# Handshakes for the output buffer and the FFN hidden buffer in a hand-synchronised attention + FFN kernel

A Trainium2 kernel in raw Bass, reviewed for correctness before it was run.

## The reference

~~~python
import numpy as np
import jax
import jax.numpy as jnp
def _softmax(x, axis=-1):
    return jax.nn.softmax(x, axis=axis)
def _gelu(x):
    return jax.nn.gelu(x, approximate=True)
def _silu(x):
    return jax.nn.silu(x)
def _sigmoid(x):
    return jax.nn.sigmoid(x)
def _layernorm(x, axis=-1, eps=1e-05):
    m = jnp.mean(x, axis=axis, keepdims=True)
    v = jnp.var(x, axis=axis, keepdims=True)
    return (x - m) / jnp.sqrt(v + eps)
def _scatter_add(tgt, idx, src, axis=0):
    return tgt.at[idx].add(src)
def _segment_sum(src, seg, n):
    return jax.ops.segment_sum(src, seg, n)
kernel_name = 'mk_sandwich_d1_jaxref_r8_c92947'
def setup_inputs(seed: int=0):
    np.random.seed(seed)
    _w = jnp.asarray
    def _L0_attn_setup():
        import jax, jax.numpy as jnp
        import numpy as np
        import math
        B, T, D = (4, 512, 256)
        H = 16
        HD = D // H
        L = 64
        K_TOP = 4
        key = jax.random.key(seed)
        ks = jax.random.split(key, 10)
        lim = 1.0 / math.sqrt(D)
        u = lambda k, shape: jax.random.uniform(k, shape, jnp.float32, -lim, lim)
        return {'hidden_states': jax.random.normal(ks[0], (B, T, D), jnp.float32), 'Wq': u(ks[1], (D, D)), 'bq': u(ks[2], (D,)), 'Wk': u(ks[3], (D, D)), 'bk': u(ks[4], (D,)), 'Wv': u(ks[5], (D, D)), 'bv': u(ks[6], (D,)), 'Wo': u(ks[7], (D, D)), 'bo': u(ks[8], (D,)), 'latent_keys': jax.random.normal(ks[9], (L, D), jnp.float32) * 0.1}
    _L0_attn_in = _L0_attn_setup()
    def _L0_ffn_setup():
        import jax, jax.numpy as jnp
        import numpy as np
        HIDDEN = 256
        INTER = 688
        LUT_SIZE = 16
        def _ghost_linear(x, idx, lut):
            w = lut[idx]
            return jnp.einsum('bsh,oh->bso', x, w)
        key = jax.random.key(seed)
        k_x, k_lut, k_g, k_u, k_d = jax.random.split(key, 5)
        x = jax.random.normal(k_x, (2, 512, HIDDEN), dtype=jnp.float32)
        lut = jax.random.normal(k_lut, (LUT_SIZE,), dtype=jnp.float32) * 0.02
        gate_idx = jax.random.randint(k_g, (INTER, HIDDEN), 0, LUT_SIZE, dtype=jnp.int32)
        up_idx = jax.random.randint(k_u, (INTER, HIDDEN), 0, LUT_SIZE, dtype=jnp.int32)
        down_idx = jax.random.randint(k_d, (HIDDEN, INTER), 0, LUT_SIZE, dtype=jnp.int32)
        return {'x': x, 'lut': lut, 'gate_idx': gate_idx, 'up_idx': up_idx, 'down_idx': down_idx}
    _L0_ffn_in = _L0_ffn_setup()
    _d = {'L0_attn_hidden_states': _L0_attn_in['hidden_states'], 'L0_attn_Wq': _L0_attn_in['Wq'], 'L0_attn_bq': _L0_attn_in['bq'], 'L0_attn_Wk': _L0_attn_in['Wk'], 'L0_attn_bk': _L0_attn_in['bk'], 'L0_attn_Wv': _L0_attn_in['Wv'], 'L0_attn_bv': _L0_attn_in['bv'], 'L0_attn_Wo': _L0_attn_in['Wo'], 'L0_attn_bo': _L0_attn_in['bo'], 'L0_attn_latent_keys': _L0_attn_in['latent_keys'], 'L0_ffn_lut': _L0_ffn_in['lut'], 'L0_ffn_gate_idx': _L0_ffn_in['gate_idx'], 'L0_ffn_up_idx': _L0_ffn_in['up_idx'], 'L0_ffn_down_idx': _L0_ffn_in['down_idx']}
    _x0 = _d['L0_attn_hidden_states']
    _d['L0_attn_hidden_states'] = jax.random.normal(jax.random.fold_in(jax.random.key(seed), 1), (1, 2048, 256), dtype=_x0.dtype)
    del _x0
    return _d
def reference(L0_attn_hidden_states, L0_attn_Wq, L0_attn_bq, L0_attn_Wk, L0_attn_bk, L0_attn_Wv, L0_attn_bv, L0_attn_Wo, L0_attn_bo, L0_attn_latent_keys, L0_ffn_lut, L0_ffn_gate_idx, L0_ffn_up_idx, L0_ffn_down_idx):
    def _L0_attn_ref(hidden_states, Wq, bq, Wk, bk, Wv, bv, Wo, bo, latent_keys):
        import jax, jax.numpy as jnp
        import numpy as np
        import math
        B, T, D = (4, 512, 256)
        H = 16
        HD = D // H
        L = 64
        K_TOP = 4
        b, t, d = hidden_states.shape
        Q = (hidden_states @ Wq.T + bq).reshape(b, t, H, HD).transpose(0, 2, 1, 3)
        K = (hidden_states @ Wk.T + bk).reshape(b, t, H, HD).transpose(0, 2, 1, 3)
        V = (hidden_states @ Wv.T + bv).reshape(b, t, H, HD).transpose(0, 2, 1, 3)
        latent = latent_keys.reshape(L, H, HD)
        attn_logits = jnp.einsum('bhtd,lhd->bhtl', Q, latent) / math.sqrt(HD)
        topk_logits, topk_idx = jax.lax.top_k(attn_logits, K_TOP)
        attn_weights = jax.nn.softmax(topk_logits, axis=-1)
        latent_h = latent.transpose(1, 0, 2)
        selected = latent_h[jnp.arange(H)[None, :, None, None], topk_idx]
        weighted = jnp.einsum('bhtk,bhtkd->bhtd', attn_weights, selected)
        attn_output = (weighted + V).transpose(0, 2, 1, 3).reshape(b, t, d)
        return attn_output @ Wo.T + bo
    def _L0_ffn_ref(x, lut, gate_idx, up_idx, down_idx):
        import jax, jax.numpy as jnp
        import numpy as np
        HIDDEN = 256
        INTER = 688
        LUT_SIZE = 16
        def _ghost_linear(x, idx, lut):
            w = lut[idx]
            return jnp.einsum('bsh,oh->bso', x, w)
        gate = _ghost_linear(x, gate_idx, lut)
        up = _ghost_linear(x, up_idx, lut)
        h = jax.nn.silu(gate) * up
        return _ghost_linear(h, down_idx, lut)
    x = L0_attn_hidden_states
    x = x + _layernorm(_L0_attn_ref(_layernorm(x, axis=-1), L0_attn_Wq, L0_attn_bq, L0_attn_Wk, L0_attn_bk, L0_attn_Wv, L0_attn_bv, L0_attn_Wo, L0_attn_bo, L0_attn_latent_keys), axis=-1)
    x = x + _layernorm(_L0_ffn_ref(_layernorm(x, axis=-1), L0_ffn_lut, L0_ffn_gate_idx, L0_ffn_up_idx, L0_ffn_down_idx), axis=-1)
    return x
_drawn_inputs = setup_inputs
def setup_inputs(seed=0):
    import zlib
    import numpy as np
    out = dict(_drawn_inputs(seed))
    spreads = {}
    factors = {'L0_attn_bq': 2.692}
    for name, (base, spread) in spreads.items():
        noise = np.random.default_rng([zlib.crc32(name.encode()), seed]).standard_normal(out[name].shape)
        drawn = base * np.exp(spread * noise) if base else spread * noise
        out[name] = jnp.asarray(drawn.astype(out[name].dtype))
    for name, factor in factors.items():
        out[name] = (out[name] * factor).astype(out[name].dtype)
    return out
~~~

## The kernel before

This version passed the check below.

~~~python
from contextlib import ExitStack
import concourse.bass as bass
from concourse import mybir
F32 = mybir.dt.float32
F32R = mybir.dt.float32r
I32 = mybir.dt.int32
ALU = mybir.AluOpType
ACT = mybir.ActivationFunctionType
AX_X = mybir.AxisListType.X
P = 128
T = 2048
D = 256
H = 16
HD = D // H
L = 64
K_TOP = 4
INTER = 688
LUT = 16
EPS = 1e-5
KC = D // P
NT = 2
G = T // (NT * P)
GT = NT * P
HC = H // KC
J = H * L // P
LROW = L + K_TOP
FC = INTER // P
TAIL = INTER - FC * P
TU = 64
NC = FC + 1
GUW = FC * 2 * P + P
WALL = KC * GUW + NC * D
SENTINEL = 3.0e38
MARK = -3.0e38
PIECES = [(i * GUW // 4, GUW // 4) for i in range(4 * KC)] + [(KC * GUW + i * NC * D // 4, NC * D // 4) for i in range(4)]
PW = max(w for _, w in PIECES)
def build(nc, x_d, wq_d, bq_d, wv_d, bv_d, wo_d, bo_d, lat_d, latT_d, lut_d, gi_d, ui_d, di_d, out_d):
    ctx = ExitStack()
    with ctx:
        def sb(name, shape, dt=F32):
            return ctx.enter_context(nc.sbuf_tensor(name, shape, dt))
        def sem(name):
            return ctx.enter_context(nc.semaphore(name))
        x = sb("x", [P, G * NT, D])
        ident = sb("ident", [P, P])
        half = sb("half", [P, NT])
        eps = sb("eps", [P, NT])
        minus = sb("minus", [P, NT])
        spare = sb("spare", [P, 1])
        ones = sb("ones", [1, P], F32R)
        pT = sb("pT", [P, J, GT])
        w32 = pT[:, 0:3 * KC, :].rearrange("p (i c) n -> p i c n", c=KC)
        whi = sb("whi", [P, 3, KC, D], F32R)
        wlo = sb("wlo", [P, 3, KC, D], F32R)
        bqv = sb("bqv", [P, 2, KC])
        bo32 = sb("bo32", [1, D])
        bohi = sb("bohi", [1, D], F32R)
        bolo = sb("bolo", [1, D], F32R)
        late = sb("late", [P, 2 * NT, D])
        dn, y = late[:, 0:NT, :], late[:, NT:2 * NT, :]
        lb32 = late[:, :, :].rearrange("p (c t) d -> p c (t d)", c=KC)
        lbhi = sb("lbhi", [P, KC, HC * L], F32R)
        lblo = sb("lblo", [P, KC, HC * L], F32R)
        lw = sb("lw", [P, J, 2 * HD])
        lut = sb("lut", [P, LUT])
        dlut = sb("dlut", [P, LUT // 2])
        idx = sb("idx", [P, WALL], I32)
        bits = sb("bits", [P, 4, PW], I32)
        cand = sb("cand", [P, LUT // 2, PW])
        fhi = sb("fhi", [P, WALL], F32R)
        flo = sb("flo", [P, WALL], F32R)
        KINDS = ("x", "a", "r", "d")
        st = {k: sb(f"st_{k}", [P, NT, 6]) for k in KINDS}
        mv = {k: sb(f"mv_{k}", [P, NT, 2]) for k in KINDS}
        ve = {k: sb(f"ve_{k}", [P, NT]) for k in KINDS}
        rstd = {k: sb(f"rstd_{k}", [P, NT]) for k in KINDS}
        mr = {k: sb(f"mr_{k}", [P, NT]) for k in KINDS}
        nb = {k: sb(f"nb_{k}", [P, NT]) for k in KINDS}
        xn = sb("xn", [P, NT, D])
        xThi = sb("xThi", [P, KC, GT], F32R)
        xTlo = sb("xTlo", [P, KC, GT], F32R)
        qhi = sb("qhi", [P, KC, GT], F32R)
        qlo = sb("qlo", [P, KC, GT], F32R)
        lg = [sb(f"lg{t}", [P, H, LROW]) for t in range(NT)]
        rep = [sb(f"rep{t}", [P, H, LROW]) for t in range(NT)]
        m8 = [sb(f"m8_{t}", [P, H, 8]) for t in range(NT)]
        e4 = [sb(f"e4_{t}", [P, H, K_TOP]) for t in range(NT)]
        w4 = [sb(f"w4_{t}", [P, H, K_TOP]) for t in range(NT)]
        s4 = [sb(f"s4_{t}", [P, H]) for t in range(NT)]
        r4 = [sb(f"r4_{t}", [P, H]) for t in range(NT)]
        pr = [sb(f"pr{t}", [P, H, L]) for t in range(NT)]
        mk = [sb(f"mk{t}", [P, H, L]) for t in range(NT)]
        ahi = sb("ahi", [P, KC, GT], F32R)
        alo = sb("alo", [P, KC, GT], F32R)
        an = sb("an", [P, NT, D])
        x2 = sb("x2", [P, NT, D])
        rn = sb("rn", [P, NT, D])
        rThi = sb("rThi", [P, KC, GT], F32R)
        rTlo = sb("rTlo", [P, KC, GT], F32R)
        th = sb("th", [P, 2, GT])
        ga = sb("ga", [P, 2, GT])
        h32 = sb("h32", [P, 2, GT])
        hhi = sb("hhi", [P, NC, GT], F32R)
        hlo = sb("hlo", [P, NC, GT], F32R)
        LP = [ctx.enter_context(nc.psum_tensor(f"LP{t}", [P, H * L], F32)) for t in range(NT)]
        GU = [ctx.enter_context(nc.psum_tensor(f"GU{i}", [P, 2, GT], F32)) for i in range(2)]
        X = ctx.enter_context(nc.psum_tensor("X", [P, KC, GT], F32))
        Y = ctx.enter_context(nc.psum_tensor("Y", [P, NT, D], F32))
        s_x0 = sem("x_first_loaded")
        s_xr = sem("x_rest_loaded")
        s_w = sem("attn_weights_loaded")
        s_lb = sem("latent_blocks_loaded")
        s_i = sem("indices_loaded")
        s_pad = sem("pads_cleared")
        s_cst = sem("constants_made")
        s_whi = sem("weights_hi_made")
        s_wlo = sem("weights_lo_made")
        s_dl = sem("lut_steps_made")
        s_bit = sem("index_bits_made")
        s_cand = sem("lut_candidates_made")
        s_sel = sem("lut_selected")
        s_sel_step = sem("lut_level_selected")
        s_fhi = sem("ffn_weights_hi_made")
        s_flo = sem("ffn_weights_lo_made")
        s_st = {k: sem(f"stats_{k}") for k in KINDS}
        s_mv = {k: sem(f"moments_{k}") for k in KINDS}
        s_ve = {k: sem(f"var_eps_{k}") for k in KINDS}
        s_rs = {k: sem(f"rstd_{k}_made") for k in KINDS}
        s_mr = {k: sem(f"mean_rstd_{k}") for k in KINDS}
        s_nb = {k: sem(f"ln_bias_{k}") for k in KINDS}
        s_xn = sem("xn_made")
        s_xT = sem("xT_in_psum")
        s_xThi = sem("xT_hi")
        s_xTlo = sem("xT_lo")
        s_q = sem("q_in_psum")
        s_qhi = sem("q_hi")
        s_qlo = sem("q_lo")
        s_l = sem("logits_in_psum")
        s_lg = sem("logits_in_sbuf")
        s_top = sem("top_found")
        s_rep = sem("top_marked")
        s_e4 = sem("top_shifted")
        s_w4 = sem("top_exps")
        s_s4 = sem("top_sums")
        s_r4 = sem("top_reciprocals")
        s_sh = sem("logits_shifted")
        s_ex = sem("exps")
        s_mk = sem("masks")
        s_pr = sem("probs")
        s_pT = sem("pT_in_psum")
        s_pTs = sem("pT_in_sbuf")
        s_a = sem("attn_in_psum")
        s_ahi = sem("attn_hi")
        s_alo = sem("attn_lo")
        s_o = sem("attn_out_in_psum")
        s_an = sem("attn_out_normed")
        s_x2 = sem("residual_made")
        s_rn = sem("residual_normed")
        s_rT = sem("rT_in_psum")
        s_rThi = sem("rT_hi")
        s_rTlo = sem("rT_lo")
        s_gu = sem("gate_up_in_psum")
        s_th = sem("tanh_made")
        s_ga = sem("gate_made")
        s_h = sem("h_made")
        s_hhi = sem("h_hi")
        s_hlo = sem("h_lo")
        s_dn = sem("down_in_psum")
        s_dnn = sem("down_normed")
        s_y = sem("out_made")
        s_out = sem("out_stored")
        N_LB = HC + 2
        def after(eng, s, value):
            if not isinstance(value, int) or value > 0:
                eng.wait_ge(s, value)
        block = ctx.enter_context(nc.Block())
        @block.sync
        def _(sp):
            xg = x_d.rearrange("(g t p) d -> g p t d", p=P, t=NT)
            sp.dma_start(x[:, 0:NT, :], xg[0]).then_inc(s_x0, 16)
            sp.dma_start(w32[:, 0, :, :], wq_d.rearrange("(c p) n -> p c n", p=P)).then_inc(s_w, 16)
            sp.dma_start(bqv[:, 0, :], bq_d).then_inc(s_w, 16)
            sp.dma_start(bqv[:, 1, :], bv_d).then_inc(s_w, 16)
            sp.wait_ge(s_pad, 1)
            for h in range(HC):
                sp.dma_start(lb32[h * HD:(h + 1) * HD, :, h * L:(h + 1) * L],
                             latT_d.rearrange("(c h d) l -> h d c l", c=KC, h=HC)[h]).then_inc(s_lb, 16)
            for e in range(2):
                sp.dma_start(lw[e * L:(e + 1) * L, :, e * HD:(e + 1) * HD],
                             lat_d.rearrange("l (j e d) -> e l j d", e=2, d=HD)[e]).then_inc(s_lb, 16)
            sp.dma_start(w32[:, 1, :, :], wv_d.rearrange("(c p) n -> p c n", p=P)).then_inc(s_w, 16)
            sp.dma_start(w32[:, 2, :, :], wo_d.rearrange("(c p) n -> p c n", p=P)).then_inc(s_w, 16)
            sp.dma_start(bo32[:, :], bo_d.rearrange("(a n) -> a n", a=1)).then_inc(s_w, 16)
            for g in range(1, G):
                sp.dma_start(x[:, g * NT:(g + 1) * NT, :], xg[g]).then_inc(s_xr, 16)
            def store(g):
                sp.wait_ge(s_y, g + 1)
                sp.dma_start(out_d[bass.ds(g * GT, GT), :].rearrange("(t p) d -> p t d", p=P), y[:, :, :])\
                  .then_inc(s_out, 16)
            with sp.Fori(0, G) as g:
                store(g)
            sp.wait_ge(s_out, 16 * G)
        @block.tensor
        def _(pe):
            def split3(out, lhs, rhs, first, last, skip=False):
                (lh, ll), (rh, rl) = lhs, rhs
                pe.matmul(out, lh, rh, start=first, stop=False, skip_group_check=skip)
                pe.matmul(out, lh, rl, start=False, stop=False, skip_group_check=skip)
                return pe.matmul(out, ll, rh, start=False, stop=last, skip_group_check=skip)
            def front(g):
                pe.wait_ge(s_xn, g + 1)
                for t in range(NT):
                    for c in range(KC):
                        last = pe.transpose(X[:, c, t * P:(t + 1) * P], xn[:, t, c * P:(c + 1) * P], ident[:, :])
                last.then_inc(s_xT, 1)
                pe.wait_ge(s_xThi, g + 1)
                pe.wait_ge(s_xTlo, g + 1)
                for m in range(KC):
                    for c in range(KC):
                        last = split3(GU[0][:, m, :],
                                      [w[:, 0, c, m * P:(m + 1) * P] for w in (whi, wlo)],
                                      [w[:, c, :] for w in (xThi, xTlo)], c == 0, c == KC - 1)
                last.then_inc(s_q, 1)
                pe.wait_ge(s_qhi, g + 1)
                pe.wait_ge(s_qlo, g + 1)
                for t in range(NT):
                    for c in range(KC):
                        last = split3(LP[t][:, c * HC * L:(c + 1) * HC * L],
                                      [w[:, c, t * P:(t + 1) * P] for w in (qhi, qlo)],
                                      [w[:, c, :] for w in (lbhi, lblo)], True, True)
                    last.then_inc(s_l, 1)
            def attend(g):
                for m in range(KC):
                    for c in range(KC):
                        split3(X[:, m, :], [w[:, 1, c, m * P:(m + 1) * P] for w in (whi, wlo)],
                               [w[:, c, :] for w in (xThi, xTlo)], m == 0 and c == 0, False, skip=True)
                for t in range(NT):
                    pe.wait_ge(s_pr, NT * g + t + 1)
                    for j in range(J):
                        last = pe.transpose(LP[t][:, j * P:(j + 1) * P],
                                            pr[t][:, 2 * j:2 * j + 2, :].rearrange("p h l -> p (h l)"), ident[:, :])
                    last.then_inc(s_pT, 1)
                pe.wait_ge(s_pTs, NT * g + NT)
                for j in range(J):
                    r, m = 32 * (j % 4), j // 4
                    last = pe.matmul(X[r:r + 2 * HD, m, :], lw[:, j, :], pT[:, j, :], start=False,
                                     stop=True, skip_group_check=True)
                last.then_inc(s_a, 1)
                pe.wait_ge(s_ahi, g + 1)
                pe.wait_ge(s_alo, g + 1)
                after(pe, s_dnn, g)
                for t in range(NT):
                    pe.matmul(Y[:, t, :], ones[:, :], bohi[:, :], start=True, stop=False)
                    pe.matmul(Y[:, t, :], ones[:, :], bolo[:, :], start=False, stop=False)
                    for c in range(KC):
                        last = split3(Y[:, t, :], [w[:, c, t * P:(t + 1) * P] for w in (ahi, alo)],
                                      [w[:, 2, c, :] for w in (whi, wlo)], False, c == KC - 1)
                last.then_inc(s_o, 1)
            def turn_residual(g):
                pe.wait_ge(s_rn, g + 1)
                for t in range(NT):
                    for c in range(KC):
                        last = pe.transpose(X[:, c, t * P:(t + 1) * P], rn[:, t, c * P:(c + 1) * P], ident[:, :])
                last.then_inc(s_rT, 1)
            def gate_up(g):
                pe.wait_ge(s_rThi, g + 1)
                pe.wait_ge(s_rTlo, g + 1)
                for f in range(NC):
                    if f >= 2:
                        pe.wait_ge(s_h, NC * g + f - 1)
                    if f < FC:
                        for u in range(2):
                            for c in range(KC):
                                at = c * GUW + (2 * f + u) * P
                                last = split3(GU[f % 2][:, u, :], [w[:, at:at + P] for w in (fhi, flo)],
                                              [w[:, c, :] for w in (rThi, rTlo)], c == 0, c == KC - 1)
                    else:
                        for c in range(KC):
                            at = c * GUW + 2 * FC * P
                            last = split3(GU[f % 2][:, 0, :], [w[:, at:at + P] for w in (fhi, flo)],
                                          [w[:, c, :] for w in (rThi, rTlo)], c == 0, c == KC - 1)
                    last.then_inc(s_gu, 1)
            def down(g):
                for f in range(NC):
                    rows = P if f < FC else TAIL
                    pe.wait_ge(s_hhi, NC * g + f + 1)
                    pe.wait_ge(s_hlo, NC * g + f + 1)
                    at = KC * GUW + f * D
                    for t in range(NT):
                        last = split3(Y[:, t, :], [w[0:rows, f, t * P:(t + 1) * P] for w in (hhi, hlo)],
                                      [w[0:rows, at:at + D] for w in (fhi, flo)], f == 0 and t == 0, f == NC - 1,
                                      skip=True)
                last.then_inc(s_dn, 1)
            def body(g):
                front(g + 1)
                turn_residual(g)
                gate_up(g)
                down(g)
                attend(g + 1)
            pe.wait_ge(s_cst, 2)
            pe.wait_ge(s_whi, 5)
            pe.wait_ge(s_wlo, 5)
            pe.wait_ge(s_lb, 16 * N_LB)
            front(0)
            attend(0)
            pe.wait_ge(s_fhi, len(PIECES))
            pe.wait_ge(s_flo, len(PIECES))
            with pe.Fori(0, G - 2) as g:
                body(g)
            body(G - 2)
            turn_residual(G - 1)
            gate_up(G - 1)
            down(G - 1)
        @block.scalar
        def _(act):
            act.dma_start(lut[:, :], lut_d.rearrange("(a n) -> a n", a=1).broadcast_to([P, LUT])).then_inc(s_i, 16)
            act.wait_ge(s_pad, 3)
            for c in range(KC):
                at = c * GUW
                pair = idx[:, at:at + 2 * FC * P].rearrange("p (f u n) -> p f u n", u=2, n=P)
                for u, src in ((0, gi_d), (1, ui_d)):
                    rows = src[c * P:(c + 1) * P, :]
                    act.dma_start(pair[:, :, u, :], rows[:, 0:FC * P].rearrange("p (f n) -> p f n", n=P))\
                       .then_inc(s_i, 16)
                    act.dma_start(idx[:, at + 2 * FC * P + u * TU:at + 2 * FC * P + u * TU + TAIL],
                                  rows[:, FC * P:INTER]).then_inc(s_i, 16)
            at = KC * GUW
            act.dma_start(idx[:, at:at + FC * D].rearrange("p (f n) -> p f n", n=D),
                          di_d[0:FC * P, :].rearrange("(f p) n -> p f n", p=P)).then_inc(s_i, 16)
            act.dma_start(idx[0:TAIL, at + FC * D:at + NC * D], di_d[FC * P:INTER, :]).then_inc(s_i, 16)
            def apply(k, dst, src, g, done, tiles):
                act.wait_ge(s_nb[k], g + 1)
                for t in range(NT):
                    last = act.activation(dst[:, t, :], src(t), ACT.Identity, bias=nb[k][:, t:t + 1],
                                          scale=rstd[k][:, t:t + 1])
                last.then_inc(done, 1)
            def norm_x(g):
                after(act, s_xT, g)
                apply("x", xn, lambda t: x[:, NT * g + t, :] if isinstance(g, int)
                      else x[:, bass.ds(NT * g + t, 1), :].rearrange("p a d -> p (a d)"), g, s_xn, None)
            def xT(g):
                act.wait_ge(s_xT, g + 1)
                act.activation(xThi[:, :, :], X[:, :, :], ACT.Copy).then_inc(s_xThi, 1)
            def q(g):
                act.wait_ge(s_q, g + 1)
                for m in range(KC):
                    last = act.activation(qhi[:, m, :], GU[0][:, m, :], ACT.Identity, bias=bqv[:, 0, m:m + 1])
                last.then_inc(s_qhi, 1)
            def logits(g, t):
                act.wait_ge(s_l, NT * g + t + 1)
                after(act, s_mk, NT * (g - 1) + t + 1)
                after(act, s_sh, NT * (g - 1) + t + 1)
                act.activation(lg[t][:, :, 0:L], LP[t][:, :].rearrange("p (h l) -> p h l", l=L), ACT.Copy)\
                   .then_inc(s_lg, 1)
            def exps(g, t):
                act.wait_ge(s_sh, NT * g + t + 1)
                act.activation(pr[t][:, :, :], pr[t][:, :, :], ACT.Exp, scale=HD ** -0.5).then_inc(s_ex, 1)
            def top_exps(g, t):
                act.wait_ge(s_e4, NT * g + t + 1)
                act.activation(w4[t][:, :, :], e4[t][:, :, :], ACT.Exp, scale=HD ** -0.5).then_inc(s_w4, 1)
            def probs_turned(g, t):
                act.wait_ge(s_pT, NT * g + t + 1)
                act.activation(pT[:, :, t * P:(t + 1) * P], LP[t][:, :].rearrange("p (j n) -> p j n", n=P), ACT.Copy)\
                   .then_inc(s_pTs, 1)
            def attn(g):
                act.wait_ge(s_a, g + 1)
                for m in range(KC):
                    last = act.activation(ahi[:, m, :], X[:, m, :], ACT.Identity, bias=bqv[:, 1, m:m + 1])
                last.then_inc(s_ahi, 1)
            def norm_attn(g):
                apply("a", an, lambda t: Y[:, t, :], g, s_an, None)
            def norm_residual(g):
                apply("r", rn, lambda t: x2[:, t, :], g, s_rn, None)
            def rT(g):
                act.wait_ge(s_rT, g + 1)
                act.activation(rThi[:, :, :], X[:, :, :], ACT.Copy).then_inc(s_rThi, 1)
            def tanh(g, f):
                rows = P if f < FC else TAIL
                act.wait_ge(s_gu, NC * g + f + 1)
                act.activation(th[0:rows, f % 2, :], GU[f % 2][0:rows, 0, :], ACT.Tanh, scale=0.5).then_inc(s_th, 1)
            def h_hi(g, f):
                rows = P if f < FC else TAIL
                act.wait_ge(s_h, NC * g + f + 1)
                act.activation(hhi[0:rows, f, :], h32[0:rows, f % 2, :], ACT.Copy).then_inc(s_hhi, 1)
            def norm_down(g):
                apply("d", dn, lambda t: Y[:, t, :], g, s_dnn, None)
            def front_part(g):
                xT(g)
                q(g)
            act.wait_ge(s_w, 16 * 6)
            act.wait_ge(s_lb, 16 * N_LB)
            act.activation(lbhi[:, :, :], lb32[:, :, :], ACT.Copy).then_inc(s_whi, 1)
            for i in range(3):
                act.activation(whi[:, i, :, :], w32[:, i, :, :], ACT.Copy).then_inc(s_whi, 1)
            act.activation(bohi[:, :], bo32[:, :], ACT.Copy).then_inc(s_whi, 1)
            norm_x(0)
            xT(0)
            q(0)
            logits(0, 0)
            logits(0, 1)
            exps(0, 0)
            top_exps(0, 0)
            exps(0, 1)
            top_exps(0, 1)
            norm_x(1)
            probs_turned(0, 0)
            probs_turned(0, 1)
            attn(0)
            for i, (a, w) in enumerate(PIECES):
                act.wait_ge(s_bit, i + 1)
                for j in range(LUT // 2):
                    last = act.activation(cand[:, j, 0:w], bits[:, 0, 0:w], ACT.Identity,
                                          bias=lut[:, 2 * j:2 * j + 1], scale=dlut[:, j:j + 1])
                last.then_inc(s_cand, 1)
                act.wait_ge(s_sel, i + 1)
                act.activation(fhi[:, a:a + w], cand[:, 0, 0:w], ACT.Copy, scale=1.0 if a < KC * GUW else 0.5)\
                   .then_inc(s_fhi, 1)
            def body(g, front=True, ahead=True):
                if front:
                    xT(g + 1)
                norm_attn(g)
                if front:
                    q(g + 1)
                    logits(g + 1, 0)
                norm_residual(g)
                if front:
                    logits(g + 1, 1)
                rT(g)
                if front:
                    top_exps(g + 1, 0)
                    exps(g + 1, 0)
                tanh(g, 0)
                for f in range(1, NC):
                    tanh(g, f)
                    h_hi(g, f - 1)
                    if front and f == 3:
                        top_exps(g + 1, 1)
                        exps(g + 1, 1)
                h_hi(g, NC - 1)
                if ahead:
                    norm_x(g + 2)
                if front:
                    probs_turned(g + 1, 0)
                    probs_turned(g + 1, 1)
                norm_down(g)
                if front:
                    attn(g + 1)
            with act.Fori(0, G - 2) as g:
                body(g)
            body(G - 2, ahead=False)
            body(G - 1, front=False, ahead=False)
        @block.vector
        def _(dve):
            def held():
                dve.memset(spare[:, :], 0.0)
            def stats(k, src, g):
                for t in range(NT):
                    last = dve.bn_stats(st[k][:, t, :], src(t))
                last.then_inc(s_st[k], 1)
                dve.wait_ge(s_st[k], g + 1)
                held()
                for t in range(NT):
                    last = dve.bn_aggr(mv[k][:, t, :], st[k][:, t, :])
                last.then_inc(s_mv[k], 1)
            def stats_x(g):
                stats("x", lambda t: x[:, NT * g + t, :] if isinstance(g, int)
                      else x[:, bass.ds(NT * g + t, 1), :].rearrange("p a d -> p (a d)"), g)
            def stats_attn(g):
                dve.wait_ge(s_o, g + 1)
                stats("a", lambda t: Y[:, t, :], g)
            def stats_residual(g):
                dve.wait_ge(s_x2, g + 1)
                stats("r", lambda t: x2[:, t, :], g)
            def stats_down(g):
                dve.wait_ge(s_dn, g + 1)
                stats("d", lambda t: Y[:, t, :], g)
            def low(dst, src, hi, done):
                return dve.tensor_tensor(dst, src, hi.bitcast(F32), ALU.subtract).then_inc(done, 1)
            def xT(g):
                dve.wait_ge(s_xThi, g + 1)
                low(xTlo[:, :, :], X[:, :, :], xThi[:, :, :], s_xTlo)
            def biased_low(dst, src, bias, hi):
                return dve.scalar_tensor_tensor(dst, src, bias, hi.bitcast(F32), ALU.add, ALU.subtract)
            def q(g):
                dve.wait_ge(s_qhi, g + 1)
                for m in range(KC):
                    last = biased_low(qlo[:, m, :], GU[0][:, m, :], bqv[:, 0, m:m + 1], qhi[:, m, :])
                last.then_inc(s_qlo, 1)
            def attn(g):
                dve.wait_ge(s_ahi, g + 1)
                for m in range(KC):
                    last = biased_low(alo[:, m, :], X[:, m, :], bqv[:, 1, m:m + 1], ahi[:, m, :])
                last.then_inc(s_alo, 1)
            def rT(g):
                dve.wait_ge(s_rThi, g + 1)
                low(rTlo[:, :, :], X[:, :, :], rThi[:, :, :], s_rTlo)
            def top(g, t, a=0, b=H):
                if a == 0:
                    dve.wait_ge(s_lg, NT * g + t + 1)
                    after(dve, s_sh, NT * (g - 1) + t + 1)
                    held()
                for h in range(a, b):
                    last = dve.max(m8[t][:, h, :], lg[t][:, h, :])
                if b == H:
                    last.then_inc(s_top, 1)
            def mark(g, t, a=0, b=H):
                for h in range(a, b):
                    last = dve.match_replace(rep[t][:, h, :], m8[t][:, h, :], lg[t][:, h, :], MARK)
                if b == H:
                    last.then_inc(s_rep, 1)
            def shift_top(g, t):
                dve.wait_ge(s_top, NT * g + t + 1)
                dve.tensor_tensor(e4[t][:, :, :], m8[t][:, :, K_TOP:2 * K_TOP],
                                  m8[t][:, :, K_TOP:K_TOP + 1].broadcast_to([P, H, K_TOP]), ALU.subtract)\
                   .then_inc(s_e4, 1)
            def masks(g, t):
                dve.wait_ge(s_w4, NT * g + t + 1)
                dve.tensor_reduce(s4[t][:, :], w4[t][:, :, :], AX_X, ALU.add).then_inc(s_s4, 1)
                dve.wait_ge(s_s4, NT * g + t + 1)
                dve.reciprocal(r4[t][:, :], s4[t][:, :]).then_inc(s_r4, 1)
                dve.wait_ge(s_r4, NT * g + t + 1)
                dve.wait_ge(s_rep, NT * g + t + 1)
                after(dve, s_pr, NT * (g - 1) + t + 1)
                dve.scalar_tensor_tensor(mk[t][:, :, :], rep[t][:, :, 0:L], MARK,
                                         r4[t][:, :].rearrange("p (h a) -> p h a", a=1).broadcast_to([P, H, L]),
                                         ALU.is_equal, ALU.mult).then_inc(s_mk, 1)
            def gate(g, f):
                rows, at, u = (P, 0, 1) if f < FC else (TAIL, TU, 0)
                dve.wait_ge(s_th, NC * g + f + 1)
                dve.scalar_tensor_tensor(ga[0:rows, f % 2, :], th[0:rows, f % 2, :], 1.0, GU[f % 2][0:rows, 0, :],
                                         ALU.add, ALU.mult).then_inc(s_ga, 1)
                dve.wait_ge(s_ga, NC * g + f + 1)
                after(dve, s_hhi, NC * g + max(f - 1, 0))
                after(dve, s_hlo, NC * g + max(f - 1, 0))
                dve.tensor_tensor(h32[0:rows, f % 2, :], ga[0:rows, f % 2, :],
                                  GU[f % 2][at:at + rows, u, :], ALU.mult).then_inc(s_h, 1)
            dve.wait_ge(s_x0, 16)
            stats_x(0)
            dve.wait_ge(s_whi, 1)
            low(lblo[:, :, :], lb32[:, :, :], lbhi[:, :, :], s_wlo)
            for i in range(3):
                dve.wait_ge(s_whi, i + 2)
                low(wlo[:, i, :, :], w32[:, i, :, :], whi[:, i, :, :], s_wlo)
            dve.wait_ge(s_whi, 5)
            low(bolo[:, :], bo32[:, :], bohi[:, :], s_wlo)
            xT(0)
            q(0)
            top(0, 0)
            shift_top(0, 0)
            mark(0, 0)
            masks(0, 0)
            top(0, 1)
            shift_top(0, 1)
            mark(0, 1)
            masks(0, 1)
            dve.wait_ge(s_xr, 16 * (G - 1))
            stats_x(1)
            attn(0)
            dve.wait_ge(s_i, 16 * (3 + 4 * KC))
            pairs = lut[:, :].rearrange("p (j e) -> p j e", e=2)
            dve.tensor_tensor(dlut[:, :], pairs[:, :, 1], pairs[:, :, 0], ALU.subtract).then_inc(s_dl, 1)
            n_sel = 0
            for i, (a, w) in enumerate(PIECES):
                if i:
                    dve.wait_ge(s_fhi, i)
                dve.wait_ge(s_sel, i) if i else None
                for b in range(4):
                    last = dve.tensor_scalar(bits[:, b, 0:w], idx[:, a:a + w], 1 << b, None, ALU.bitwise_and)
                if i == 0:
                    dve.wait_ge(s_dl, 1)
                last.then_inc(s_bit, 1)
                dve.wait_ge(s_bit, i + 1)
                dve.wait_ge(s_cand, i + 1)
                for b in range(1, 4):
                    step = 1 << (b - 1)
                    for j in range(0, LUT // 2, 2 * step):
                        last = dve.copy_predicated(cand[:, j, 0:w], bits[:, b, 0:w], cand[:, j + step, 0:w])
                        n_sel += 1
                    if b < 3:
                        last.then_inc(s_sel_step, 1)
                        dve.wait_ge(s_sel_step, 2 * i + b)
                last.then_inc(s_sel, 1)
                dve.wait_ge(s_sel, i + 1)
                dve.wait_ge(s_fhi, i + 1)
                dve.scalar_tensor_tensor(flo[:, a:a + w], cand[:, 0, 0:w], 1.0 if a < KC * GUW else 0.5,
                                         fhi[:, a:a + w].bitcast(F32), ALU.mult, ALU.subtract).then_inc(s_flo, 1)
                dve.wait_ge(s_flo, i + 1)
            def body(g, front=True, ahead=True):
                if front:
                    xT(g + 1)
                stats_attn(g)
                if front:
                    q(g + 1)
                    top(g + 1, 0)
                    shift_top(g + 1, 0)
                stats_residual(g)
                if front:
                    mark(g + 1, 0)
                rT(g)
                if front:
                    masks(g + 1, 0)
                    top(g + 1, 1, 0, HC)
                gate(g, 0)
                if front:
                    top(g + 1, 1, HC, H)
                    shift_top(g + 1, 1)
                gate(g, 1)
                if front:
                    mark(g + 1, 1, 0, HC)
                gate(g, 2)
                if front:
                    mark(g + 1, 1, HC, H)
                gate(g, 3)
                if front:
                    masks(g + 1, 1)
                gate(g, 4)
                gate(g, 5)
                if ahead:
                    stats_x(g + 2)
                stats_down(g)
                if front:
                    attn(g + 1)
            with dve.Fori(0, G - 2) as g:
                body(g)
            body(G - 2, ahead=False)
            body(G - 1, front=False, ahead=False)
        @block.gpsimd
        def _(pool):
            pool.memset(lb32[:, :, :], 0.0)
            pool.memset(lw[:, :, :], 0.0).then_inc(s_pad, 1)
            for c in range(KC):
                pool.memset(idx[:, c * GUW + 2 * FC * P:(c + 1) * GUW], 0)
            pool.memset(idx[:, KC * GUW + FC * D:WALL], 0).then_inc(s_pad, 2)
            pool.memset(half[:, :], -0.5)
            pool.memset(eps[:, :], EPS)
            pool.memset(minus[:, :], -1.0)
            pool.memset(ones[:, :].bitcast(F32), 1.0)
            for t in range(NT):
                pool.memset(lg[t][:, :, L:LROW], SENTINEL)
            pool.memset(ident[:, :], 0.0).then_inc(s_cst, 1)
            pool.wait_ge(s_cst, 1)
            pool.affine_select(out=ident[:, :], in_=ident[:, :], compare_op=ALU.not_equal, fill=1.0,
                               base=0, pattern=[[-1, P]], channel_multiplier=1).then_inc(s_cst, 1)
            pool.wait_ge(s_cst, 2)
            def rstds(k, g):
                pool.wait_ge(s_mv[k], g + 1)
                pool.tensor_tensor(ve[k][:, :], mv[k][:, :, 1], eps[:, :], ALU.add).then_inc(s_ve[k], 1)
                pool.wait_ge(s_ve[k], g + 1)
                pool.tensor_tensor(rstd[k][:, :], ve[k][:, :], half[:, :], ALU.pow).then_inc(s_rs[k], 1)
                pool.wait_ge(s_rs[k], g + 1)
                pool.tensor_tensor(mr[k][:, :], mv[k][:, :, 0], rstd[k][:, :], ALU.mult).then_inc(s_mr[k], 1)
                pool.wait_ge(s_mr[k], g + 1)
                pool.tensor_tensor(nb[k][:, :], mr[k][:, :], minus[:, :], ALU.mult).then_inc(s_nb[k], 1)
            def residual(g):
                pool.wait_ge(s_an, g + 1)
                src = x[:, NT * g:NT * g + NT, :] if isinstance(g, int) else x[:, bass.ds(NT * g, NT), :]
                pool.tensor_tensor(x2[:, :, :], an[:, :, :], src, ALU.add).then_inc(s_x2, 1)
            def shift(g, t):
                pool.wait_ge(s_top, NT * g + t + 1)
                after(pool, s_pT, NT * (g - 1) + t + 1)
                pool.tensor_tensor(pr[t][:, :, :], lg[t][:, :, 0:L],
                                   m8[t][:, :, K_TOP:K_TOP + 1].broadcast_to([P, H, L]), ALU.subtract)\
                    .then_inc(s_sh, 1)
            def probs(g, t):
                pool.wait_ge(s_ex, NT * g + t + 1)
                pool.wait_ge(s_mk, NT * g + t + 1)
                pool.tensor_tensor(pr[t][:, :, :], pr[t][:, :, :], mk[t][:, :, :], ALU.mult).then_inc(s_pr, 1)
            def h_lo(g, f):
                rows = P if f < FC else TAIL
                pool.wait_ge(s_hhi, NC * g + f + 1)
                pool.tensor_tensor(hlo[0:rows, f, :], h32[0:rows, f % 2, :], hhi[0:rows, f, :].bitcast(F32),
                                   ALU.subtract).then_inc(s_hlo, 1)
            def output(g):
                pool.wait_ge(s_dnn, g + 1)
                after(pool, s_out, 16 * g)
                pool.tensor_tensor(y[:, :, :], dn[:, :, :], x2[:, :, :], ALU.add).then_inc(s_y, 1)
            rstds("x", 0)
            shift(0, 0)
            probs(0, 0)
            shift(0, 1)
            probs(0, 1)
            rstds("x", 1)
            def body(g, front=True, ahead=True):
                rstds("a", g)
                residual(g)
                rstds("r", g)
                if front:
                    shift(g + 1, 0)
                    probs(g + 1, 0)
                h_lo(g, 0)
                h_lo(g, 1)
                if front:
                    shift(g + 1, 1)
                h_lo(g, 2)
                h_lo(g, 3)
                if front:
                    probs(g + 1, 1)
                h_lo(g, 4)
                h_lo(g, 5)
                if ahead:
                    rstds("x", g + 2)
                rstds("d", g)
                output(g)
            with pool.Fori(0, G - 2) as g:
                body(g)
            body(G - 2, ahead=False)
            body(G - 1, front=False, ahead=False)
def kernel(**inputs):
    import numpy as np
    import concourse.bacc as bacc
    from concourse.bass_utils import run_bass_kernel_spmd
    def a(name):
        return np.asarray(inputs[name])
    lay = np.ascontiguousarray
    arrays = {
        "x_in": lay(a("L0_attn_hidden_states")[0]),
        "wq_in": lay(a("L0_attn_Wq").T), "bq_in": lay(a("L0_attn_bq").reshape(KC, P).T),
        "wv_in": lay(a("L0_attn_Wv").T), "bv_in": lay(a("L0_attn_bv").reshape(KC, P).T),
        "wo_in": lay(a("L0_attn_Wo").T), "bo_in": lay(a("L0_attn_bo")),
        "lat_in": lay(a("L0_attn_latent_keys")), "latT_in": lay(a("L0_attn_latent_keys").T),
        "lut_in": lay(a("L0_ffn_lut")),
        "gate_in": lay(a("L0_ffn_gate_idx").T), "up_in": lay(a("L0_ffn_up_idx").T),
        "down_in": lay(a("L0_ffn_down_idx").T),
    }
    nc = bacc.Bacc("TRN2", target_bir_lowering=False, num_devices=1)
    args = [nc.dram_tensor(n, v.shape, mybir.dt.from_np(v.dtype), kind="ExternalInput").ap() for n, v in arrays.items()]
    out = nc.dram_tensor("out", (T, D), F32, kind="ExternalOutput").ap()
    build(nc, *args, out)
    r = run_bass_kernel_spmd(nc, [arrays], core_ids=[0])
    return r.results[0]["out"].reshape(1, T, D)
~~~

## The change

The output buffer `y` gets a credit. A Pool memset at start-up adds 16 to `s_out`, so every trip of `output` waits for a positive count, `16 * (g + 1)`, and the final wait on the sync engine rises by the same 16. In the gate step, the waits on `s_hhi` and `s_hlo` stay only where a slot of `h32` is reused inside one group. For the first two tiles of a group, the wait on the previous group's down projection already covers the reuse.

~~~diff
--- before.py
+++ after.py
@@ -198,9 +198,9 @@
                 sp.dma_start(out_d[bass.ds(g * GT, GT), :].rearrange("(t p) d -> p t d", p=P), y[:, :, :])\
                   .then_inc(s_out, 16)
             with sp.Fori(0, G) as g:
                 store(g)
-            sp.wait_ge(s_out, 16 * G)
+            sp.wait_ge(s_out, 16 * (G + 1))
         @block.tensor
         def _(pe):
             def split3(out, lhs, rhs, first, last, skip=False):
                 (lh, ll), (rh, rl) = lhs, rhs
@@ -529,10 +529,11 @@
                 dve.wait_ge(s_th, NC * g + f + 1)
                 dve.scalar_tensor_tensor(ga[0:rows, f % 2, :], th[0:rows, f % 2, :], 1.0, GU[f % 2][0:rows, 0, :],
                                          ALU.add, ALU.mult).then_inc(s_ga, 1)
                 dve.wait_ge(s_ga, NC * g + f + 1)
-                after(dve, s_hhi, NC * g + max(f - 1, 0))
-                after(dve, s_hlo, NC * g + max(f - 1, 0))
+                if f >= 2:
+                    dve.wait_ge(s_hhi, NC * g + f - 1)
+                    dve.wait_ge(s_hlo, NC * g + f - 1)
                 dve.tensor_tensor(h32[0:rows, f % 2, :], ga[0:rows, f % 2, :],
                                   GU[f % 2][at:at + rows, u, :], ALU.mult).then_inc(s_h, 1)
             dve.wait_ge(s_x0, 16)
             stats_x(0)
@@ -632,9 +633,9 @@
                 pool.memset(idx[:, c * GUW + 2 * FC * P:(c + 1) * GUW], 0)
             pool.memset(idx[:, KC * GUW + FC * D:WALL], 0).then_inc(s_pad, 2)
             pool.memset(half[:, :], -0.5)
             pool.memset(eps[:, :], EPS)
-            pool.memset(minus[:, :], -1.0)
+            pool.memset(minus[:, :], -1.0).then_inc(s_out, 16)
             pool.memset(ones[:, :].bitcast(F32), 1.0)
             for t in range(NT):
                 pool.memset(lg[t][:, :, L:LROW], SENTINEL)
             pool.memset(ident[:, :], 0.0).then_inc(s_cst, 1)
@@ -671,9 +672,9 @@
                 pool.tensor_tensor(hlo[0:rows, f, :], h32[0:rows, f % 2, :], hhi[0:rows, f, :].bitcast(F32),
                                    ALU.subtract).then_inc(s_hlo, 1)
             def output(g):
                 pool.wait_ge(s_dnn, g + 1)
-                after(pool, s_out, 16 * g)
+                pool.wait_ge(s_out, 16 * (g + 1))
                 pool.tensor_tensor(y[:, :, :], dn[:, :, :], x2[:, :, :], ALU.add).then_inc(s_y, 1)
             rstds("x", 0)
             shift(0, 0)
             probs(0, 0)
~~~

## The check

The check is the build for the chip, then a run in the instruction-level simulator with its race detector on. The run must end, and the outputs must be finite and agree with the reference within bounds. The ways it can end:

A. it passes
B. a data race: two accesses to the same memory (SBUF, PSUM or DRAM) that nothing orders, a PSUM bank conflict among them
C. a semaphore race: a wait that different increments can meet, or an increment or clear that is not ordered with a wait and can change what the wait sees
D. deadlock or hang: instructions wait on each other for ever, whether the build finds the cycle, the simulator stops, or the run times out
E. NaN or inf turns up in an output or on the way
F. wrong values: finite, but they differ from the reference by more than the check allows
G. a read of memory that was never written or still holds another tile's data, or an access out of bounds
H. the build refuses the kernel: no space, an operand or instruction that the hardware rules do not allow, or a check of the builder such as low-precision accumulation
I. the chip stops the program with an error

## The review, before the run

Constants: G = 8, NT = 2, FC = 5, NC = 6. `h32` has two slots, indexed `f % 2`.

**`h32`, the removed waits.** DVE writes it in `gate`. ACT reads it in `h_hi` and Pool reads it in `h_lo`.
- For f ≥ 2 the wait value `NC * g + f - 1` is the old one. It covers the readers of tile f-2, the last users of that slot.
- For f = 0 and f = 1 the old wait was `NC * g`, which meant all readers of the previous group. Now nothing is written there.
- The last readers of slot 0 are `h_hi(g-1, 4)` and `h_lo(g-1, 4)`. Those of slot 1 are the f = 5 pair.
- PE's `down(g-1)` waits `s_hhi` and `s_hlo` at `NC * g + f + 1` for every f of its group, and only its last matmul raises `s_dn`.
- DVE runs `stats_down(g-1)` with `dve.wait_ge(s_dn, g + 1)` at the end of body g-1, before any `gate(g, ·)`. All twelve reads are therefore ordered before the write, through PE.
- Group 0 has no earlier reader. The peeled bodies G-2 and G-1 keep the same order.
- The removed waits told DVE nothing it had not learned from `s_dn`, so no other buffer (`mv`, `mk`, `ga`, GU) loses an edge.
- `dve.wait_ge(s_ga, ...)` still guards the read of `ga` after its write.

**`y` and `s_out`.** Pool writes `y`, and the SP DMA reads it.
- The seed brings the count to 16, and store g brings it to 16 + 16(g+1).
- `output(g)` waits 16(g+1), which is the seed plus stores 0 to g-1. This is the old condition shifted by 16.
- Trip 0 waits 16, already issued by Pool itself. Trip 1 waits 32. The peeled trips 6 and 7 wait 112 and 128.
- Before trip 7 the count reaches 16 + 7·16 = 128. SP finally waits 16·9 = 144 = 16 + 8·16. There is no shortfall and no early release.

**Can a wait be met by the wrong increments?**
- Store 0 is issued only after `s_y` ≥ 1. That needs `output(0)`, which needs the seed, so the seed's increment precedes every DMA increment.
- Store g cannot start until `output(g)` has passed its wait, so only one store is in flight.
- Partial counts from the DMA engines cannot reach the next threshold until all 16 have landed.

**Deadlock.** The seed sits on `pool.memset(minus...)`, which waits for nothing. Each later wait depends only on an earlier store. The gate change only removes waits.

**Legality.** A Pool compute instruction raising a semaphore by more than 1 already occurs in the passing version: `.then_inc(s_pad, 2)`. The new part is an increment of 16, and a semaphore shared by a compute engine and a DMA. The Trainium skill's page "DMA: Bandwidth & Descriptors" advises a dedicated DMA semaphore that is 0 at first use, and this one holds 16. By the arithmetic above the counts stay exact multiples of 16 at every wait, so the mechanism works. Only a tool check that forbids the mixture could object.

**Unchanged and safe.**
- `minus` is still written before `s_cst`, and Pool waits on `s_cst` before `rstds`.
- `late` aliases `lb32`, `dn` and `y`; its early readers finish long before the first `norm_down`.
- PSUM ownership of X, Y, GU and LP is untouched.
- Shapes, dtypes, numerics and the tail rows of f = 5 are untouched.

The place that deserves the least trust is `.then_inc(s_out, 16)` on the memset, because it gives one semaphore two kinds of producer. The ordering there is closed by `s_y`.

Chances: A 80%, B 4%, C 6%, D 2%, E 1%, F 1%, G 1%, H 4%, I 1%.

Forecast: A

## The result

The version passed the check.

## Which parts matter

Each of these was run through the same check:

- the change without its part at lines 202 to 202 (from `sp.wait_ge(s_out, 16 * G)`) of the kernel before: failed with a semaphore race ("SemaphoreRace: The program ends on core 0 but no engine of the core is ordered after these semaphore increments. Wait for each on core 0 before the program ends (a plain Pool drain also waits for Pool's own DMAs): /   semaphore $180 out_stored: SP (I-91) (incremented it to 144)")
- the change without its part at lines 533 to 534 (from `after(dve, s_hhi, NC * g + max(f - 1, 0))`) of the kernel before: passed the check
- the change without its part at lines 636 to 636 (from `pool.memset(minus[:, :], -1.0)`) of the kernel before: deadlocked ("DeadlockException: Deadlock detected! / simulate(): machine quiescent with 12 timeline(s) still parked — deadlock: /   core 0 I-1577: parked on SemWait { wait: SyncWait { sync_type: semaphore, id: 145, ant_name: Some("q_hi"), wait_mode: sem_ge_reg, wait_value: None, wait_reg: Some("DVE_tmp_1563") }, receive_overhead_ns: 7 }")

## Why

The riskiest place is `s_out`, now raised by two kinds of producer. The Pool memset adds 16 at start-up, and each store on the sync engine adds 16 when its data has landed. The final total is 16 + 8·16 = 144.

**The waits in `output`.** `pool.wait_ge(s_out, 16 * (g + 1))` asks for the seed plus stores 0 to g-1. Trip 0 asks for 16 and trip 1 for 32. The peeled calls for groups 6 and 7 ask for 112 and 128. Store g is issued only after `sp.wait_ge(s_y, g + 1)`, and `output(g)` raises `s_y` after its own wait. So only one store is in flight, a partly landed store cannot reach the next threshold, and `y` is rewritten only after its last store has finished reading it.

**The seed.** The run without `.then_inc(s_out, 16)` on the memset deadlocked. Pool comes to `output(0)` late in its body for g = 0 and asks for 16. Only a store could supply that, and store 0 asks for `s_y` at 1, which only `output(0)` raises.

The printed line names a DVE wait on `q_hi`, which is a consequence. ACT's body for g = 1 calls `norm_attn(1)` before `q(2)`. `norm_attn(1)` needs Pool's `rstds("a", 1)`, and that stands after `output(0)`. DVE passes `stats_attn(1)` and parks in `q(2)`. The message prints one of twelve parked timelines and no wait value, so the trip comes from counting through the code.

**The final wait.** With `sp.wait_ge(s_out, 16 * G)` left in place, the run ended in a semaphore race. A wait for 128 is met by the seed and stores 0 to 6. Nothing is then ordered after the increment to 144, which is store 7. `16 * (G + 1)` covers it.

**The wait in `output`, left as it was.** Not run. With the seed present, `after(pool, s_out, 16 * g)` would be met one store early: at g = 1 it asks for 16, which the seed alone gives. `y` could then be overwritten while store 0 reads it.

**`h32` across groups.** For f = 0 and 1 `gate` now has no wait on `s_hhi` or `s_hlo` for the readers of the previous group. PE's `down(g-1)` waits for `s_hhi` and `s_hlo` at `NC * g + f + 1` (with g that group's number) for every f, and its last matmul raises `s_dn`. DVE's `stats_down` waits for `s_dn` at the end of that body, before the next `gate`. All reads by ACT and Pool therefore come before the rewrite. The full version passed without the old waits, and the run that kept them passed too, so in this order they were redundant.

**`h32` inside a group.** For f ≥ 2 the waits at `NC * g + f - 1` cover the readers of tile f-2, the previous user of the slot. `down(g)` finishes only after all six tiles, so it cannot serve here. Dropping both waits would leave DVE's write unordered against `h_lo` (ACT's `h_hi(g, f - 2)` stands before the `tanh(g, f)` that `gate` waits for); not run.

The runs do not show whether the new form is faster.

## On a chip

The Trainium skill's page "DMA: Bandwidth & Descriptors" says to dedicate a DMA semaphore that is 0 at first DMA use, while `s_out` holds 16 by then and is also raised by Pool. The arithmetic in the code uses only full multiples of 16, as that page asks, but no run on a chip is shown.

## The review in hindsight

The review was right. Two steps decided it. It shifted the whole count by the seed and compared the thresholds it listed (16, 32, 112, 128, then 144). It also followed the deleted waits through `down` to `s_dn` and `stats_down`, which the passing run bears out.

Its main remaining doubt, that a tool check might forbid a semaphore shared by a compute engine and a DMA, is settled for this kernel, in the build and the simulator, by the pass.

One small flaw: for `late` it says that the early readers "finish long before" the first `norm_down`. That is timing, not order. The order is there: DVE issues `low(lblo...)` before its later statistics, and ACT's `norm_down(0)` waits on `s_nb["d"]`, which Pool raises only after `s_mv["d"]` from DVE.

## What to carry to other kernels

When a semaphore gets a starting credit, shift every wait on it by the same amount, the one at the end of the program included. For a semaphore that DMAs raise, the rule under On a chip asks for 0 at first DMA use, so such a credit rests here on the simulator alone. Here a stale final wait gave a semaphore race, and a missing credit gave a deadlock whose printed waiter stood on another engine and another semaphore. Before dropping a cross-engine wait, check that another wait on the same engine, ahead of the write, already follows all the same readers, as `s_dn` does here, and that no other buffer relied on the dropped wait. Trace that path for each slot, and keep the waits where the slot is reused before that path completes.
